# A change to a kernel

A Trainium2 kernel in raw Bass. Each change is traced through the code before it is run; then its result is given, and at the end why.

## The inputs

From the reference program:

~~~python
kernel_name = 'mk_dlrm_tower_d1_rec_r8_9862b5'
~~~

The reference program's inputs, by name, type and shape:

~~~text
dense_ctx: float32 [2048, 16]
ids: int32 [2048, 27]
tbl_0: float32 [125000, 128]
tbl_1: float32 [12500, 128]
tbl_2: float32 [12500, 128]
tbl_3: float32 [1250, 128]
tbl_4: float32 [1000, 128]
tbl_5: float32 [1000, 128]
tbl_6: float32 [12500, 128]
tbl_7: float32 [1000, 128]
tbl_8: float32 [12500, 128]
tbl_9: float32 [12500, 128]
tbl_10: float32 [1250, 128]
tbl_11: float32 [1000, 128]
tbl_12: float32 [1250, 128]
tbl_13: float32 [1000, 128]
tbl_14: float32 [1250, 128]
tbl_15: float32 [12500, 128]
tbl_16: float32 [1000, 128]
tbl_17: float32 [12500, 128]
tbl_18: float32 [1000, 128]
tbl_19: float32 [1250, 128]
tbl_20: float32 [1250, 128]
tbl_21: float32 [1000, 128]
tbl_22: float32 [1000, 128]
tbl_23: float32 [1000, 128]
tbl_24: float32 [1250, 128]
tbl_25: float32 [1000, 128]
tbl_26: float32 [1000, 128]
W_top1: float32 [367, 512]
b_top1: float32 [512]
W_top2: float32 [512, 256]
b_top2: float32 [256]
W_top3: float32 [256, 1]
~~~

## The kernel

This version passes the check below. Parts that the changes do not touch are left out, as marked.

~~~python
import concourse.bass as bass
from concourse import mybir
from collections import namedtuple
from contextlib import ExitStack
BATCH = 2048
FEATURES = 27
TABLE_ROWS = [125000, 12500, 12500, 1250, 1000, 1000, 12500, 1000, 12500, 12500, 1250, 1000, 1250, 1000, 1250, 12500,
              1000, 12500, 1000, 1250, 1250, 1000, 1000, 1000, 1250, 1000, 1000]
DIM = 128
DENSE = 16
HIDDEN1 = 512
HIDDEN2 = 256
P = 128
N_LOOKUP = 11
LOOKUP_ROWS = min(TABLE_ROWS)
LOOKUP = [f for f in range(FEATURES) if TABLE_ROWS[f] == LOOKUP_ROWS][:N_LOOKUP]
GATHER = [f for f in range(FEATURES) if f not in LOOKUP]
PART_ROWS = 8
LOOKUP_PARTS = LOOKUP_ROWS // PART_ROWS
EVEN_PARTS = LOOKUP_PARTS // 16 * 16
TABLE_LOADS = 2 * 16
ORDER = GATHER + LOOKUP
CHUNK = 256
N_CHUNKS = BATCH // CHUNK
GROUP = 4
LANE = CHUNK // GROUP
HALVES = CHUNK // P
PER_TILE = 2
TILES = GROUP // PER_TILE
TILE_COLS = P // TILES
COLS = PER_TILE * FEATURES
FIRSTS = FEATURES - 1
FIRST_COLS = PER_TILE * FIRSTS
HALF_LANE = LANE // HALVES
DIST = (FEATURES - 1) // 2
N_TILES = (9, 9, 8)
K_TILES = len(N_TILES)
PAIR_ROWS = N_TILES[0] * DIST
LAST = FEATURES - 1
DIAGONAL = FEATURES + 1
PAIR_RUNS = ((0, 0, 1, N_TILES[0], DIST), (1, 0, N_TILES[0] * DIAGONAL + 1, N_TILES[1], DIST),
# ... lines 42 to 45 left out
DENSE_ROWS = (P - PAIR_ROWS, DENSE - (P - PAIR_ROWS), 0)
K_ROWS = tuple(PAIR_ROWS + d for d in DENSE_ROWS)
SLOT_SIZES = (4, 4, 4, 4)
SLOTS = [list(range(sum(SLOT_SIZES[:g]), sum(SLOT_SIZES[:g + 1]))) for g in range(len(SLOT_SIZES))]
N_GATHERS = HALVES * len(SLOTS)
T_PER_BANK = 8
N_GRAMS = LANE // T_PER_BANK
HALF_GRAMS = N_GRAMS // HALVES
GRAM_BANKS = 2
UNIT_ROWS = 2
UNITS_PER_TABLE = PART_ROWS // UNIT_ROWS
N_UNITS = N_LOOKUP * UNITS_PER_TABLE
UNIT_RING = 4
TABLES_PER_PART = 2
ID_PARTS = -(-N_LOOKUP // TABLES_PER_PART)
PART_TABLES = [list(range(N_LOOKUP))[part * TABLES_PER_PART:(part + 1) * TABLES_PER_PART] for part in range(ID_PARTS)]
UNITS_PER_PART = TABLES_PER_PART * UNITS_PER_TABLE
FIRST_LOOKUP = 8
EXTRA = list(range(len(GATHER) + FIRST_LOOKUP, FEATURES))
FIRST_UNITS = FIRST_LOOKUP * UNITS_PER_TABLE
FIRST_PARTS = FIRST_LOOKUP // TABLES_PER_PART
LATE_PART = 4
LOOKUP_BANKS = 2
GATHER_BANKS = 2
STAGES = 4
TABLES_AHEAD = 2
FIRST_GATHERS = 0.2
EARLY_UNITS = 28
GRAMS_FROM, GRAMS_TO = 0.08, (0.64, 0.94)
SPLIT_FROM, SPLIT_TO = 0.25, 0.60
LAYERS = ("layer1", "layer2", "layer3")
LAYERS_AT = (0.66, 0.80, 0.92)
Tower = namedtuple("Tower", ["z", "h1", "h2", "y"])
def merged(*timed):
    return [event for at, event in sorted((pair for events in timed for pair in events), key=lambda pair: pair[0])]
def spread(events, first=0.0, end=1.0, offset=0.5):
    return [(first + (end - first) * (n + offset) / len(events), event) for n, event in enumerate(events)]
def grams_of(c, h):
    return [("gram", c, h * HALF_GRAMS + b) for b in range(HALF_GRAMS)]
def gathers_of(c, h):
    return [("gather", c, h * len(SLOTS) + g) for g in range(len(SLOTS))]
def splits_of(c):
    return [("split", c, k) for k in range(K_TILES)]
def layers_of(c):
    return [(layer, c, None) for layer in LAYERS]
def units_before(c):
    return 0 if isinstance(c, int) and c == 0 else c * N_UNITS - (N_UNITS - FIRST_UNITS)
def lookups_before(c):
    return 0 if isinstance(c, int) and c == 0 else c * N_LOOKUP - (N_LOOKUP - FIRST_LOOKUP - HALVES)
def lookup_bank(c, p, k):
    return k % LOOKUP_BANKS if isinstance(c, int) and c == 0 else (lookups_before(1) + (p - 1) * N_LOOKUP + k) % LOOKUP_BANKS
def ids_loads(c, part):
    return c + 1 if part < FIRST_PARTS else c
def first_order():
    order = merged(spread([("unit", 0, u) for u in range(FIRST_UNITS)]), spread(gathers_of(0, 0), FIRST_GATHERS, 1.0))
    return order + [("extra", 0, h) for h in range(HALVES)]
def half_order(c, h):
    if h == 1:
        return merged(spread([("unit", c + 1, u) for u in range(EARLY_UNITS)]), spread(gathers_of(c, 1), offset=0.6),
                      spread(grams_of(c, 0), GRAMS_FROM, GRAMS_TO[h]))
    events = [spread([("unit", c, u) for u in range(EARLY_UNITS, N_UNITS)]), spread(gathers_of(c, 0), offset=0.6),
              spread(grams_of(c - 1, 1), GRAMS_FROM, GRAMS_TO[h])]
    if c > 1:
        events.append(spread(splits_of(c - 2), SPLIT_FROM, SPLIT_TO))
        events.append(list(zip(LAYERS_AT, layers_of(c - 2))))
    return merged(*events)
def last_order():
    c = N_CHUNKS - 1
    order = merged(spread(gathers_of(c, 1), offset=0.9), spread(grams_of(c, 0), 0.0, 0.4),
                   spread(splits_of(c - 1), 0.45, 0.9))
    first, *others = layers_of(c - 1)
    order += grams_of(c, 1) + [("store", c, 1), first, ("load", c, None)] + others
    return order + splits_of(c) + layers_of(c)
def dlrm_tower(nc, dense_t, ids, lookup_ids, tables, w1, b1, w2, b2, w3, y_out):
    fp32, fp32r, i32 = mybir.dt.float32, mybir.dt.float32r, mybir.dt.int32
    ALU, ACT = mybir.AluOpType, mybir.ActivationFunctionType
    o1_tiles, o2_tiles = HIDDEN1 // P, HIDDEN2 // P
    LAYER_BANKS = 2
    TILES_PER_BANK = o1_tiles // LAYER_BANKS
    with ExitStack() as ctx:
        def sbuf(name, shape, dt=fp32):
            return ctx.enter_context(nc.sbuf_tensor(name, shape, dt))
        def psum(name):
            return ctx.enter_context(nc.psum_tensor(name, [P, 512], fp32))
        def semaphore(name):
            return ctx.enter_context(nc.semaphore(name))
        x_dram = nc.dram_tensor("gram_dram", [2, FIRSTS, FEATURES, GROUP, LANE], fp32, kind="Internal").ap()
        identity = sbuf("identity", [P, P])
# ... lines 134 to 142 left out
        gram = [sbuf(f"gram{h}", [P, FEATURES, PER_TILE, HALF_LANE]) for h in range(HALVES)]
# ... lines 144 to 146 left out
        z_hi = sbuf("z_hi", [P, K_TILES, CHUNK], fp32r)
        z_lo = sbuf("z_lo", [P, K_TILES, CHUNK], fp32r)
        w1_hi = sbuf("w1_hi", [P, K_TILES, HIDDEN1], fp32r)
        w1_lo = sbuf("w1_lo", [P, K_TILES, HIDDEN1], fp32r)
        STAGE_COLS = STAGES * PART_ROWS * DIM
        w1_flat = emb[1][:, :, :, :].rearrange("p t f s -> p (t f s)")[:, STAGE_COLS:STAGE_COLS + K_TILES * HIDDEN1]
        w1_sb = w1_flat.rearrange("p (k o) -> p k o", k=K_TILES)
        w2_sb = sbuf("w2_sb", [P, o1_tiles, HIDDEN2])
        w3_sb = sbuf("w3_sb", [P, o2_tiles])
        b1_sb = sbuf("b1_sb", [P, o1_tiles])
        b2_sb = sbuf("b2_sb", [P, o2_tiles])
        h1_rest = sbuf("h1_rest", [P, o1_tiles - K_TILES, CHUNK])
        h2_first = sbuf("h2_first", [P, CHUNK])
        spare = emb[0][:, :, :, :].rearrange("p t f s -> p (t f s)").rearrange("p (k b) -> p k b", b=CHUNK)
        def tower(z_sb, h1_more, h2_one):
            h1_sb = [z_sb[:, k, :] for k in range(K_TILES)] + [h1_more[:, k, :] for k in range(o1_tiles - K_TILES)]
            return Tower(z_sb, h1_sb, [h2_one, h1_sb[0]], h1_more[0:1, 0, :])
        usual = tower(z[:, :, :], h1_rest[:, :, :], h2_first[:, :])
        final = tower(spare[:, 0:K_TILES, :], spare[:, K_TILES:o1_tiles, :], spare[:, o1_tiles, :])
        gather_ps = [psum(f"gather_ps{i}") for i in range(GATHER_BANKS)]
        extra_ps = [psum(f"lookup_ps{i}") for i in range(LOOKUP_BANKS)]
        lookup_ps = [bank[:, 0:CHUNK] for bank in extra_ps]
        gram_ps = [psum(f"gram_ps{i}") for i in range(GRAM_BANKS)]
        layer_ps = [psum(f"layer_ps{i}") for i in range(LAYER_BANKS)]
        w1_in = semaphore("w1_in")
        weights_in = semaphore("weights_in")
        ident_zero = semaphore("ident_zero")
        consts_ready = semaphore("consts_ready")
        row_number_ready = semaphore("row_number_ready")
        stage_in = [semaphore(f"stage_in{i}") for i in range(STAGES)]
        table_hi_ready = semaphore("table_hi_ready")
        table_lo_ready = semaphore("table_lo_ready")
        index_ready = [semaphore(f"index_ready{p}") for p in range(2)]
        rows_in = [semaphore(f"rows_in{k}") for k in range(N_GATHERS)]
        extra_in = [semaphore(f"extra_in{h}") for h in range(HALVES)]
        extra_done = semaphore("extra_done")
        transposed = semaphore("transposed")
        gather_out = semaphore("gather_out")
        ids_ready = [semaphore(f"ids_ready{part}") for part in range(ID_PARTS)]
        unit_ready = semaphore("unit_ready")
        unit_free = semaphore("unit_free")
        lookup_out = semaphore("lookup_out")
        gram_cleared = semaphore("gram_cleared")
        gram_full = semaphore("gram_full")
        gram_out = semaphore("gram_out")
        x_written = [semaphore(f"x_written{h}") for h in range(HALVES)]
        z_ready = semaphore("z_ready")
        final_z_ready = semaphore("final_z_ready")
        z_cleared = semaphore("z_cleared")
        z_hi_ready = semaphore("z_hi_ready")
        z_split = semaphore("z_split")
        w1_hi_ready = semaphore("w1_hi_ready")
        w1_split = semaphore("w1_split")
        l1_full = semaphore("l1_full")
        h1_ready = semaphore("h1_ready")
        l2_full = semaphore("l2_full")
        h2_ready = semaphore("h2_ready")
        l3_full = semaphore("l3_full")
        y_ready = semaphore("y_ready")
        y_stored = semaphore("y_stored")
        sp_passed = semaphore("sp_passed")
        pool_passed = semaphore("pool_passed")
        act_passed = semaphore("act_passed")
        ROWS_FREE = N_GATHERS
        GATHER_FREE = GATHER_BANKS
        LOOKUP_FREE = LOOKUP_BANKS
        GRAM_FREE = GRAM_BANKS
        DMA_FREE = 16
        L1_FREE = LAYER_BANKS
# ... lines 216 to 218 left out
        WEIGHT_LOADS = 16 * 4
        X_WRITES = 16 * GROUP
        Z_READS = 16 * (len(PAIR_RUNS) + 2)
        SP_SAMPLES, ACT_SAMPLES = (0, 1), (2, 3)
        SP_RUNS, ACT_RUNS = (0, 1, 3), (2, 4, 5)
        def settle(engine):
            passed = {nc.sync: sp_passed, nc.gpsimd: pool_passed, nc.scalar: act_passed}
            engine.sem_inc(passed[engine], 1)
        def copy_grams(b):
            src = gram_ps[b % GRAM_BANKS][:, 0:T_PER_BANK * COLS].rearrange("m (t n s) -> m n s t", s=PER_TILE, n=FEATURES)
            h, t = b // HALF_GRAMS, b % HALF_GRAMS * T_PER_BANK
            nc.scalar.copy(gram[h][:, :, :, t:t + T_PER_BANK], src).then_inc(gram_out, 1)
        def stage(i):
            flat = emb[1][:, :, :, :].rearrange("p t f s -> p (t f s)")
            return flat[0:LOOKUP_PARTS, i * PART_ROWS * DIM:(i + 1) * PART_ROWS * DIM]
        first_steps = half_order(0, 1) + half_order(1, 0)
        loop_steps = [event for c in (1, 2) for event in half_order(c, 1) + half_order(c + 1, 0)]
        def store_sample(engine, p, h, s):
            t_half = slice(h * HALF_LANE, (h + 1) * HALF_LANE)
            tile, of_tile = divmod(s, PER_TILE)
            first = tile * TILE_COLS + of_tile
            engine.dma_start(x_dram[p, :, :, s, t_half], gram[h][first:first + FIRST_COLS - of_tile:PER_TILE, :, of_tile, :]
                             ).then_inc(x_written[h], 16)
        def load_pairs(engine, p, k, to, ready):
            tile, row, first, n, dist = PAIR_RUNS[k]
            base = p * FIRSTS * FEATURES * CHUNK + first * CHUNK
            if dist is None:
                runs, rows_in_run = [[FEATURES * CHUNK, n]], 1
            else:
                runs, rows_in_run = [[DIAGONAL * CHUNK, n]] + ([[CHUNK, dist]] if dist > 1 else []), dist
            src = bass.AP(x_dram.tensor, base, runs + [[1, CHUNK]])
            engine.dma_start(to.z[row:row + n * rows_in_run, tile, :], src).then_inc(ready, 16)
        block = ctx.enter_context(nc.Block())
        @block.sync
        def _(sp):
# ... lines 254 to 256 left out
            def load_index(c, p):
                sp.dma_start(index[p][:, :, :].rearrange("p h f -> p (h f)"), ids[bass.ds(c * P, P), :]).then_inc(index_ready[p], 16)
            def load_ids(c, part):
                columns = slice(PART_TABLES[part][0] * CHUNK, (PART_TABLES[part][-1] + 1) * CHUNK)
                src = lookup_ids[bass.ds(c, 1), columns].rearrange("c b -> (c b)")
                sp.dma_start(ids_all[part][:, :, :].rearrange("p k b -> p (k b)"), src.partition_broadcast(P)
                             ).then_inc(ids_ready[part], 16)
            def load_table(k):
                src = tables[LOOKUP[k]].rearrange("(p r) d -> p (r d)", r=PART_ROWS)
                for part in (slice(0, EVEN_PARTS), slice(EVEN_PARTS, LOOKUP_PARTS)):
                    sp.dma_start(stage(k % STAGES)[part, :], src[part, :]).then_inc(stage_in[k % STAGES], 16)
            def prefetch_ids(c, part):
                sp.wait_ge(unit_ready, units_before(c - 1) + (PART_TABLES[part][-1] + 1) * UNITS_PER_TABLE)
                settle(sp)
                load_ids(c, part)
            def prefetch_index(c, p):
                sp.wait_ge(transposed, (c - 1) * N_GATHERS + ROWS_FREE)
                settle(sp)
                load_index(c, p)
            def load_dense(c, to, ready):
                sp.dma_start(to.z[PAIR_ROWS:K_ROWS[0], 0, :],
                             dense_t[0:DENSE_ROWS[0], bass.ds(c * CHUNK, CHUNK)]).then_inc(ready, 16)
                sp.dma_start(to.z[PAIR_ROWS:K_ROWS[1], 1, :],
                             dense_t[DENSE_ROWS[0]:DENSE, bass.ds(c * CHUNK, CHUNK)]).then_inc(ready, 16)
            def load_z(c, p):
                sp.wait_ge(l3_full, c + L3_FREE)
                settle(sp)
                load_dense(c, usual, z_ready)
                for h in range(HALVES):
                    sp.wait_ge(x_written[h], (c + 1) * X_WRITES + DMA_FREE)
                settle(sp)
                for k in range(len(PAIR_RUNS)):
                    load_pairs(sp, p, k, usual, z_ready)
            def store_grams(c, p, h, samples=range(GROUP)):
                sp.wait_ge(gram_out, c * N_GRAMS + (h + 1) * HALF_GRAMS + GRAM_FREE)
                settle(sp)
                for s in samples:
                    store_sample(sp, p, h, s)
# ... lines 295 to 322 left out
            def next_chunk(c, p):
                prefetch_index(c + 2, p)
                for part in range(LATE_PART - 1):
                    prefetch_ids(c + 2, part)
                store_grams(c, p, 0)
                prefetch_ids(c + 2, LATE_PART - 1)
            def step(c, p):
                store_grams(c - 1, 1 - p, 1)
                for part in range(LATE_PART, ID_PARTS):
                    prefetch_ids(c + 1, part)
                load_z(c - 1, 1 - p)
                sp.wait_ge(z_ready, (c - 1) * Z_READS + DMA_FREE)
                next_chunk(c, p)
# ... lines 336 to 341 left out
            load_dense(last, final, final_z_ready)
            load_z(last - 1, 0)
            sp.wait_ge(z_ready, (last - 1) * Z_READS + DMA_FREE)
            store_grams(last, 1, 0)
            store_grams(last, 1, 1, SP_SAMPLES)
            for h in range(HALVES):
                sp.wait_ge(x_written[h], N_CHUNKS * X_WRITES + DMA_FREE)
            for k in SP_RUNS:
                load_pairs(sp, 1, k, final, final_z_ready)
            for part in range(LATE_PART):
                sp.wait_ge(ids_ready[part], ids_loads(N_CHUNKS, part) * 16)
            sp.wait_ge(index_ready[N_CHUNKS % 2], (N_CHUNKS // 2 + 1) * 16)
            sp.wait_ge(y_stored, 16 * N_CHUNKS + DMA_FREE)
        @block.gpsimd
        def _(pool):
            def gather_extra(h):
                pool.wait_ge(z_cleared, 1)
                settle(pool)
                for j, n in enumerate(EXTRA):
                    pool.indirect_dma_start(
                        extra_rows[h][:, j * DIM:(j + 1) * DIM], None, tables[ORDER[n]],
                        bass.IndirectOffsetOnAxis(index[0][:, h, ORDER[n]:ORDER[n] + 1], 0)).then_inc(extra_in[h], 16)
            def gathers(c, p, use, extras=()):
                pool.wait_ge(index_ready[p], (use + 1) * 16)
                settle(pool)
                for k in range(N_GATHERS):
                    h, g = divmod(k, len(SLOTS))
                    if g == 0 and h in extras:
                        gather_extra(h)
                    pool.wait_ge(transposed, c * N_GATHERS + k + 1)
                    settle(pool)
                    for j, n in enumerate(SLOTS[g]):
                        f = ORDER[n]
                        pool.indirect_dma_start(
                            rows[k][:, j * DIM:(j + 1) * DIM], None, tables[f],
                            bass.IndirectOffsetOnAxis(index[p][:, h, f:f + 1], 0)).then_inc(rows_in[k], 16)
            nc.gpsimd.iota(row_number_int[:, :], [[1, PART_ROWS]], base=0, channel_multiplier=PART_ROWS
                           ).then_inc(consts_ready, 1)
            nc.gpsimd.memset(identity[:, :], 0.0).then_inc(ident_zero, 1)
            pool.wait_ge(ident_zero, 1)
            nc.gpsimd.affine_select(out=identity[:, :], in_=identity[:, :], compare_op=ALU.not_equal, fill=1.0,
                                    base=0, pattern=[[-1, P]], channel_multiplier=1).then_inc(consts_ready, 1)
            gathers(0, 0, 0, range(HALVES))
            gathers(1, 1, 0)
            for i in range(N_CHUNKS // 2 - 1):
                gathers(i * 2 + 2, 0, i + 1)
                gathers(i * 2 + 3, 1, i + 1)
        @block.tensor
        def _(pe):
# ... lines 391 to 402 left out
            def lookup_unit(c, p, u):
                k, part = divmod(u, UNITS_PER_TABLE)
                if part == 0:
                    pe.wait_ge(lookup_out, lookups_before(c) + k + 1)
                pe.wait_ge(unit_ready, units_before(c) + u + 1)
                for r in range(UNIT_ROWS):
                    row = part * UNIT_ROWS + r
                    for table in (table_hi, table_lo):
                        last = nc.tensor.matmul(lookup_ps[lookup_bank(c, p, k)], table[:, k, row, :],
                                                one_hot[u % UNIT_RING][:, r, :],
                                                start=(row == 0 and table is table_hi),
                                                stop=(row == PART_ROWS - 1 and table is table_lo))
                last.then_inc(unit_free, 1)
            def extra(h):
                pe.wait_ge(extra_in[h], 16 * len(EXTRA))
                pe.wait_ge(lookup_out, FIRST_LOOKUP + h + 1)
                for j in range(len(EXTRA)):
                    last = nc.tensor.transpose(extra_ps[h][:, j * P:(j + 1) * P],
                                               extra_rows[h][:, j * DIM:(j + 1) * DIM], identity[:, :])
                last.then_inc(extra_done, 1)
            def gram_bank(c, p, b):
# ... lines 424 to 428 left out
                for t in range(T_PER_BANK):
                    for tile in range(TILES):
                        group = emb[p][:, (b * T_PER_BANK + t) * TILES + tile, :, :].rearrange("d f s -> d (f s)")
                        columns = slice(tile * TILE_COLS, tile * TILE_COLS + FIRST_COLS)
                        last = nc.tensor.matmul(gram_ps[b % GRAM_BANKS][columns, t * COLS:(t + 1) * COLS],
                                                group[:, 0:FIRST_COLS], group, start=True, stop=True)
                last.then_inc(gram_full, 1)
            def layer1(c, to):
                pe.wait_ge(y_ready, c + 1)
                for bank in range(LAYER_BANKS):
                    for j in range(TILES_PER_BANK):
                        o = bank * TILES_PER_BANK + j
                        halves = ((w1_hi, z_hi), (w1_hi, z_lo), (w1_lo, z_hi))
                        products = [(k, w_half, z_half) for k in range(K_TILES) for w_half, z_half in halves]
                        for n, (k, w_half, z_half) in enumerate(products):
                            if o == 0 and n % len(halves) == 0:
                                pe.wait_ge(z_split, c * K_TILES + k + 1)
                            last = nc.tensor.matmul(layer_ps[bank][:, j * CHUNK:(j + 1) * CHUNK],
                                                    w_half[0:K_ROWS[k], k, o * P:(o + 1) * P],
                                                    z_half[0:K_ROWS[k], k, :],
                                                    start=(n == 0), stop=(n == len(products) - 1))
                    last.then_inc(l1_full, 1)
            def layer2(c, to):
                for o in range(o2_tiles):
                    for k in range(o1_tiles):
                        if o == 0 and k % TILES_PER_BANK == 0:
                            pe.wait_ge(h1_ready, c * LAYER_BANKS + k // TILES_PER_BANK + 1)
                        last = nc.tensor.matmul(layer_ps[o][:, 0:CHUNK], w2_sb[:, k, o * P:(o + 1) * P], to.h1[k],
                                                start=(k == 0), stop=(k == o1_tiles - 1))
                    last.then_inc(l2_full, 1)
            def layer3(c, to):
                for k in range(o2_tiles):
                    pe.wait_ge(h2_ready, c * o2_tiles + k + 1)
                    last = nc.tensor.matmul(layer_ps[0][0:1, 0:CHUNK], w3_sb[:, k:k + 1], to.h2[k],
                                            start=(k == 0), stop=(k == o2_tiles - 1))
                last.then_inc(l3_full, 1)
            def run(c0, p0, order):
                for what, c, k in order:
                    if what == "gram":
                        gram_bank(c0 + c, (p0 + c) % 2, k)
                    elif what == "gather":
                        gather(c0 + c, k)
                    elif what == "unit":
                        lookup_unit(c0 + c, (p0 + c) % 2, k)
                    elif what == "layer1":
                        layer1(c0 + c, final if c == N_CHUNKS - 1 else usual)
                    elif what == "layer2":
                        layer2(c0 + c, final if c == N_CHUNKS - 1 else usual)
                    elif what == "layer3":
                        layer3(c0 + c, final if c == N_CHUNKS - 1 else usual)
            pe.wait_ge(consts_ready, 2)
            for what, c, k in first_order():
                if what == "gather":
# ... lines 482 to 500 left out
        def _(act):
# ... lines 502 to 513 left out
            def copy_lookup(c, p, k):
                if isinstance(c, int) and (c, k) == (1, 0):
                    act.wait_ge(table_lo_ready, N_LOOKUP)
                    act.wait_ge(w1_split, 1)
                act.wait_ge(unit_free, units_before(c) + (k + 1) * UNITS_PER_TABLE + UNIT_RING)
                src = lookup_ps[lookup_bank(c, p, k)].rearrange("d (t s) -> d t s", s=PER_TILE)
                nc.scalar.activation(emb[p][:, :, len(GATHER) + k, :], src, ACT.Copy).then_inc(lookup_out, 1)
            def copy_extra(h):
                act.wait_ge(extra_done, h + 1)
                dst = emb[0][:, h * P // PER_TILE:(h + 1) * P // PER_TILE, EXTRA[0]:EXTRA[-1] + 1, :]
                src = extra_ps[h][:, 0:len(EXTRA) * P].rearrange("d (f t s) -> d t f s", f=len(EXTRA), s=PER_TILE)
                nc.scalar.activation(dst, src, ACT.Copy).then_inc(lookup_out, 1)
            def split_high(c, k, to, ready, reads):
                if k == 0:
                    act.wait_ge(ready, reads)
                    act.wait_ge(l1_full, c * LAYER_BANKS + L1_FREE)
                nc.scalar.activation(z_hi[:, k, :], to.z[:, k, :], ACT.Copy).then_inc(z_hi_ready, 1)
            def store_last():
                act.wait_ge(gram_out, N_CHUNKS * N_GRAMS + GRAM_FREE)
                for s in ACT_SAMPLES:
                    store_sample(act, 1, 1, s)
            def load_last():
                for h in range(HALVES):
                    act.wait_ge(x_written[h], N_CHUNKS * X_WRITES + DMA_FREE)
                for k in ACT_RUNS:
                    load_pairs(act, 1, k, final, final_z_ready)
            def relu1(c, to):
                if to is usual:
                    act.wait_ge(y_stored, c * 16 + DMA_FREE)
                for bank in range(LAYER_BANKS):
                    act.wait_ge(l1_full, c * LAYER_BANKS + bank + 1 + L1_FREE)
                    for j in range(TILES_PER_BANK):
                        o = bank * TILES_PER_BANK + j
                        last = nc.scalar.activation(to.h1[o], layer_ps[bank][:, j * CHUNK:(j + 1) * CHUNK],
                                                    ACT.Relu, bias=b1_sb[:, o:o + 1])
                    last.then_inc(h1_ready, 1)
            def relu2(c, to):
                for o in range(o2_tiles):
                    act.wait_ge(l2_full, c * o2_tiles + o + 1)
                    nc.scalar.activation(to.h2[o], layer_ps[o][:, 0:CHUNK], ACT.Relu, bias=b2_sb[:, o:o + 1]
                                         ).then_inc(h2_ready, 1)
            def copy_y(c, to):
                act.wait_ge(l3_full, c + 1 + L3_FREE)
                nc.scalar.activation(to.y, layer_ps[0][0:1, 0:CHUNK], ACT.Copy).then_inc(y_ready, 1)
                act.wait_ge(y_ready, c + 2)
                settle(act)
                act.dma_start(y_out[bass.ds(c * CHUNK, CHUNK), :].rearrange("b o -> o b"),
                              to.y).then_inc(y_stored, 16)
            def run(c0, p0, order):
                for what, c, k in order:
                    if what == "gram":
                        if k % HALF_GRAMS == 0 and c > 0:
                            act.wait_ge(x_written[k // HALF_GRAMS], (c0 + c) * X_WRITES + DMA_FREE)
                        act.wait_ge(gram_full, (c0 + c) * N_GRAMS + k + 1)
                        copy_grams(k)
                    elif what == "gather":
                        copy_gather(c0 + c, (p0 + c) % 2, k)
                    elif what == "unit":
                        if k % UNITS_PER_TABLE == UNITS_PER_TABLE - 1:
                            copy_lookup(c0 + c, (p0 + c) % 2, k // UNITS_PER_TABLE)
                    elif what == "split":
                        if c == N_CHUNKS - 1:
                            split_high(c, k, final, final_z_ready, Z_READS)
                        else:
                            split_high(c0 + c, k, usual, z_ready, (c0 + c + 1) * Z_READS + DMA_FREE)
                    elif what == "store":
                        store_last()
                    elif what == "load":
                        load_last()
                    elif what == "layer1":
                        relu1(c0 + c, final if c == N_CHUNKS - 1 else usual)
                    elif what == "layer2":
                        relu2(c0 + c, final if c == N_CHUNKS - 1 else usual)
                    elif what == "layer3":
                        copy_y(c0 + c, final if c == N_CHUNKS - 1 else usual)
            def table_high(k):
                act.wait_ge(stage_in[k % STAGES], (k // STAGES + 1) * TABLE_LOADS)
                nc.scalar.activation(table_hi[:, k, :, :].rearrange("p r d -> p (r d)"), stage(k % STAGES), ACT.Copy
                                     ).then_inc(table_hi_ready, 1)
# ... lines 593 to 617 left out
        def _(dve):
            def make_unit(c, u):
                k, part = divmod(u, UNITS_PER_TABLE)
                if u % UNITS_PER_PART == 0:
                    dve.wait_ge(ids_ready[u // UNITS_PER_PART], ids_loads(c, u // UNITS_PER_PART) * 16)
                dve.wait_ge(unit_free, units_before(c) + u + 1)
                table_ids = ids_all[u // UNITS_PER_PART][0:LOOKUP_PARTS, k % TABLES_PER_PART, :]
                for r in range(UNIT_ROWS):
                    row = part * UNIT_ROWS + r
                    last = nc.vector.tensor_scalar(one_hot[u % UNIT_RING][:, r, :], table_ids,
                                                   row_number[0:LOOKUP_PARTS, row:row + 1], None, ALU.is_equal)
                last.then_inc(unit_ready, 1)
            def table_low(k):
                dve.wait_ge(table_hi_ready, k + 1)
                nc.vector.tensor_tensor(table_lo[:, k, :, :].rearrange("p r d -> p (r d)"), stage(k % STAGES),
                                        table_hi[:, k, :, :].rearrange("p r d -> p (r d)").bitcast(fp32),
                                        ALU.subtract).then_inc(table_lo_ready, 1)
            def split_low(c, k, to):
                dve.wait_ge(z_hi_ready, c * K_TILES + k + 1)
                nc.vector.tensor_tensor(z_lo[:, k, :], to.z[:, k, :], z_hi[:, k, :].bitcast(fp32), ALU.subtract
                                        ).then_inc(z_split, 1)
            def run(c0, order, end=None):
                for what, c, k in order:
                    if what == "unit":
                        ahead, u = divmod(k + UNIT_RING, N_UNITS)
                        if end is None or (c + ahead) * N_UNITS + u < end:
                            make_unit(c0 + c + ahead, u)
                    elif what == "split":
                        split_low(c0 + c, k, final if c == N_CHUNKS - 1 else usual)
            for bank in range(GRAM_BANKS):
                nc.vector.memset(gram_ps[bank][:, :], 0.0).then_inc(gram_cleared, 1)
            nc.vector.memset(z[:, :, :], 0.0).then_inc(z_cleared, 1)
            dve.wait_ge(consts_ready, 1)
            nc.vector.tensor_copy(row_number[:, :], row_number_int[:, :]).then_inc(row_number_ready, 1)
            dve.wait_ge(row_number_ready, 1)
            for k in range(FIRST_LOOKUP):
                if k == TABLES_AHEAD:
                    dve.wait_ge(w1_hi_ready, 1)
                    for n in range(K_TILES):
                        last = nc.vector.tensor_tensor(w1_lo[0:K_ROWS[n], n, :], w1_sb[0:K_ROWS[n], n, :],
                                                       w1_hi[0:K_ROWS[n], n, :].bitcast(fp32), ALU.subtract)
                    last.then_inc(w1_split, 1)
                table_low(k)
                for u in range(k * UNITS_PER_TABLE, (k + 1) * UNITS_PER_TABLE):
                    make_unit(0, u)
            for u in range(UNIT_RING):
                make_unit(1, u)
            for k in range(FIRST_LOOKUP, N_LOOKUP):
                table_low(k)
            run(0, first_steps)
            for i in range(N_CHUNKS // 2 - 1):
                run(i * 2, loop_steps)
            run(0, last_order(), N_CHUNKS * N_UNITS)
def layer1_row_order():
    order, dense = [], FEATURES * (FEATURES - 1) // 2
    for k in range(K_TILES):
        elements = []
        for tile, row, first, n, dist in PAIR_RUNS:
# ... lines 676 to 684 left out
def kernel(**inputs):
# ... lines 686 to 688 left out
    def columns(v):
        return np.ascontiguousarray(np.asarray(v).reshape(-1, P).T)
# ... lines 691 to 708 left out
    aps = {k: nc.dram_tensor(k, v.shape, mybir.dt.from_np(v.dtype), kind="ExternalInput").ap()
           for k, v in arrays.items()}
    y = nc.dram_tensor("y", (BATCH, 1), mybir.dt.float32, kind="ExternalOutput").ap()
# ... lines 712 to 716 left out
~~~

## The check

Each version is built for the chip and then run in the instruction-level simulator with its race detector on. The run must end, and the outputs must be finite and agree with the reference within bounds. A version can fail by a data race, a semaphore race, a deadlock, NaN or inf, wrong values, a read of memory that it has not written, or a refusal by the build. The simulator fills memory that was never written with NaN and refuses most reads of bytes that still belong to an earlier tile.

## Change 1, to the kernel above

~~~diff
--- before.py
+++ after.py
@@ -75,7 +75,8 @@
 SPLIT_FROM, SPLIT_TO = 0.25, 0.60
 LAYERS = ("layer1", "layer2", "layer3")
 LAYERS_AT = (0.66, 0.80, 0.92)
-Tower = namedtuple("Tower", ["z", "h1", "h2", "y"])
+LAST_CHUNK = N_CHUNKS - 1
+Tower = namedtuple("Tower", ["z", "columns", "h1", "h2", "y", "l1_ps", "l2_ps", "y_ps"])
 def merged(*timed):
     return [event for at, event in sorted((pair for events in timed for pair in events), key=lambda pair: pair[0])]
 def spread(events, first=0.0, end=1.0, offset=0.5):
@@ -113,9 +114,10 @@
     c = N_CHUNKS - 1
     order = merged(spread(gathers_of(c, 1), offset=0.9), spread(grams_of(c, 0), 0.0, 0.4),
                    spread(splits_of(c - 1), 0.45, 0.9))
-    first, *others = layers_of(c - 1)
-    order += grams_of(c, 1) + [("store", c, 1), first, ("load", c, None)] + others
-    return order + splits_of(c) + layers_of(c)
+    before = layers_of(c - 1)
+    order += grams_of(c, 1) + [("store", c, 1), before[0], ("load", c, 1)] + splits_of(c)
+    order += [event for pair in zip(before[1:] + [None], layers_of(c)) for event in pair[::-1] if event is not None]
+    return order + splits_of(c + 1) + layers_of(c + 1)
 def dlrm_tower(nc, dense_t, ids, lookup_ids, tables, w1, b1, w2, b2, w3, y_out):
     fp32, fp32r, i32 = mybir.dt.float32, mybir.dt.float32r, mybir.dt.int32
     ALU, ACT = mybir.AluOpType, mybir.ActivationFunctionType
@@ -130,6 +132,7 @@
         def semaphore(name):
             return ctx.enter_context(nc.semaphore(name))
         x_dram = nc.dram_tensor("gram_dram", [2, FIRSTS, FEATURES, GROUP, LANE], fp32, kind="Internal").ap()
+        last_x = x_dram[LAST_CHUNK % 2, :, :, :, :].rearrange("m n s t -> m n (s t)").rearrange("m n (h s t) -> m n h s t", h=HALVES, s=GROUP)
         identity = sbuf("identity", [P, P])
         index = [sbuf(f"index{p}", [P, HALVES, FEATURES], i32) for p in range(2)]
         rows = [sbuf(f"rows{i}", [P, len(SLOTS[i % len(SLOTS)]) * DIM]) for i in range(N_GATHERS)]
@@ -158,16 +161,28 @@
         h1_rest = sbuf("h1_rest", [P, o1_tiles - K_TILES, CHUNK])
         h2_first = sbuf("h2_first", [P, CHUNK])
         spare = emb[0][:, :, :, :].rearrange("p t f s -> p (t f s)").rearrange("p (k b) -> p k b", b=CHUNK)
-        def tower(z_sb, h1_more, h2_one):
-            h1_sb = [z_sb[:, k, :] for k in range(K_TILES)] + [h1_more[:, k, :] for k in range(o1_tiles - K_TILES)]
-            return Tower(z_sb, h1_sb, [h2_one, h1_sb[0]], h1_more[0:1, 0, :])
-        usual = tower(z[:, :, :], h1_rest[:, :, :], h2_first[:, :])
-        final = tower(spare[:, 0:K_TILES, :], spare[:, K_TILES:o1_tiles, :], spare[:, o1_tiles, :])
+        Y_TILES = 4
+        Y_STEP = P // Y_TILES
         gather_ps = [psum(f"gather_ps{i}") for i in range(GATHER_BANKS)]
         extra_ps = [psum(f"lookup_ps{i}") for i in range(LOOKUP_BANKS)]
         lookup_ps = [bank[:, 0:CHUNK] for bank in extra_ps]
         gram_ps = [psum(f"gram_ps{i}") for i in range(GRAM_BANKS)]
         layer_ps = [psum(f"layer_ps{i}") for i in range(LAYER_BANKS)]
+        def tower(z_sb, h1_more, h2_one, columns, l1_ps, l2_ps, y_ps):
+            n = columns.stop - columns.start
+            h1_sb = [z_sb[:, k, columns] for k in range(K_TILES)] + [h1_more[:, k, columns] for k in range(o1_tiles - K_TILES)]
+            return Tower(z_sb, columns, h1_sb, [h2_one[:, columns], h1_sb[0]], h1_sb[K_TILES][:, 0:n // Y_TILES],
+                         l1_ps, l2_ps, y_ps)
+        def final_tower(h):
+            out = [extra_ps[h][:, o * P:(o + 1) * P] for o in range(o1_tiles)]
+            return tower(spare[:, 0:K_TILES, :], spare[:, K_TILES:o1_tiles, :], spare[:, o1_tiles, :],
+                         slice(h * P, (h + 1) * P), out, out[0:o2_tiles], extra_ps[h])
+        usual = tower(z[:, :, :], h1_rest[:, :, :], h2_first[:, :], slice(0, CHUNK),
+                      [layer_ps[o // TILES_PER_BANK][:, o % TILES_PER_BANK * CHUNK:(o % TILES_PER_BANK + 1) * CHUNK]
+                       for o in range(o1_tiles)], [layer_ps[o][:, 0:CHUNK] for o in range(o2_tiles)], layer_ps[0])
+        final = [final_tower(h) for h in range(HALVES)]
+        def tower_of(c):
+            return usual if c < LAST_CHUNK else final[c - LAST_CHUNK]
         w1_in = semaphore("w1_in")
         weights_in = semaphore("weights_in")
         ident_zero = semaphore("ident_zero")
@@ -191,7 +206,7 @@
         gram_out = semaphore("gram_out")
         x_written = [semaphore(f"x_written{h}") for h in range(HALVES)]
         z_ready = semaphore("z_ready")
-        final_z_ready = semaphore("final_z_ready")
+        final_z_ready = [semaphore(f"final_z_ready{h}") for h in range(HALVES)]
         z_cleared = semaphore("z_cleared")
         z_hi_ready = semaphore("z_hi_ready")
         z_split = semaphore("z_split")
@@ -233,21 +248,22 @@
             return flat[0:LOOKUP_PARTS, i * PART_ROWS * DIM:(i + 1) * PART_ROWS * DIM]
         first_steps = half_order(0, 1) + half_order(1, 0)
         loop_steps = [event for c in (1, 2) for event in half_order(c, 1) + half_order(c + 1, 0)]
-        def store_sample(engine, p, h, s):
+        def store_sample(engine, p, h, s, last=False):
             t_half = slice(h * HALF_LANE, (h + 1) * HALF_LANE)
             tile, of_tile = divmod(s, PER_TILE)
             first = tile * TILE_COLS + of_tile
-            engine.dma_start(x_dram[p, :, :, s, t_half], gram[h][first:first + FIRST_COLS - of_tile:PER_TILE, :, of_tile, :]
+            out = last_x[:, :, h, s, :] if last else x_dram[p, :, :, s, t_half]
+            engine.dma_start(out, gram[h][first:first + FIRST_COLS - of_tile:PER_TILE, :, of_tile, :]
                              ).then_inc(x_written[h], 16)
         def load_pairs(engine, p, k, to, ready):
             tile, row, first, n, dist = PAIR_RUNS[k]
-            base = p * FIRSTS * FEATURES * CHUNK + first * CHUNK
+            base = p * FIRSTS * FEATURES * CHUNK + first * CHUNK + to.columns.start
             if dist is None:
                 runs, rows_in_run = [[FEATURES * CHUNK, n]], 1
             else:
                 runs, rows_in_run = [[DIAGONAL * CHUNK, n]] + ([[CHUNK, dist]] if dist > 1 else []), dist
-            src = bass.AP(x_dram.tensor, base, runs + [[1, CHUNK]])
-            engine.dma_start(to.z[row:row + n * rows_in_run, tile, :], src).then_inc(ready, 16)
+            src = bass.AP(x_dram.tensor, base, runs + [[1, to.columns.stop - to.columns.start]])
+            engine.dma_start(to.z[row:row + n * rows_in_run, tile, to.columns], src).then_inc(ready, 16)
         block = ctx.enter_context(nc.Block())
         @block.sync
         def _(sp):
@@ -273,25 +289,29 @@
                 sp.wait_ge(transposed, (c - 1) * N_GATHERS + ROWS_FREE)
                 settle(sp)
                 load_index(c, p)
-            def load_dense(c, to, ready):
-                sp.dma_start(to.z[PAIR_ROWS:K_ROWS[0], 0, :],
-                             dense_t[0:DENSE_ROWS[0], bass.ds(c * CHUNK, CHUNK)]).then_inc(ready, 16)
-                sp.dma_start(to.z[PAIR_ROWS:K_ROWS[1], 1, :],
-                             dense_t[DENSE_ROWS[0]:DENSE, bass.ds(c * CHUNK, CHUNK)]).then_inc(ready, 16)
+            def load_dense(c):
+                src = dense_t[:, bass.ds(c * CHUNK, CHUNK)]
+                sp.dma_start(z[PAIR_ROWS:K_ROWS[0], 0, :], src[0:DENSE_ROWS[0], :]).then_inc(z_ready, 16)
+                sp.dma_start(z[PAIR_ROWS:K_ROWS[1], 1, :], src[DENSE_ROWS[0]:DENSE, :]).then_inc(z_ready, 16)
+            def load_last_dense(h):
+                src = dense_t[:, LAST_CHUNK * CHUNK:N_CHUNKS * CHUNK].rearrange("k (s h t) -> k h s t", s=GROUP, h=HALVES)
+                for k, rows_of in ((0, slice(0, DENSE_ROWS[0])), (1, slice(DENSE_ROWS[0], DENSE))):
+                    to = final[h].z[PAIR_ROWS:K_ROWS[k], k, final[h].columns].rearrange("p (s t) -> p s t", s=GROUP)
+                    sp.dma_start(to, src[rows_of, h, :, :]).then_inc(final_z_ready[h], 16)
             def load_z(c, p):
                 sp.wait_ge(l3_full, c + L3_FREE)
                 settle(sp)
-                load_dense(c, usual, z_ready)
+                load_dense(c)
                 for h in range(HALVES):
                     sp.wait_ge(x_written[h], (c + 1) * X_WRITES + DMA_FREE)
                 settle(sp)
                 for k in range(len(PAIR_RUNS)):
                     load_pairs(sp, p, k, usual, z_ready)
-            def store_grams(c, p, h, samples=range(GROUP)):
+            def store_grams(c, p, h, samples=range(GROUP), last=False):
                 sp.wait_ge(gram_out, c * N_GRAMS + (h + 1) * HALF_GRAMS + GRAM_FREE)
                 settle(sp)
                 for s in samples:
-                    store_sample(sp, p, h, s)
+                    store_sample(sp, p, h, s, last)
             load_index(0, 0)
             load_table(0)
             load_ids(0, 0)
@@ -339,19 +359,22 @@
                 step(i * 2 + 2, 0)
             last = N_CHUNKS - 1
             store_grams(last - 1, 0, 1)
-            load_dense(last, final, final_z_ready)
+            for h in range(HALVES):
+                load_last_dense(h)
             load_z(last - 1, 0)
             sp.wait_ge(z_ready, (last - 1) * Z_READS + DMA_FREE)
-            store_grams(last, 1, 0)
-            store_grams(last, 1, 1, SP_SAMPLES)
-            for h in range(HALVES):
-                sp.wait_ge(x_written[h], N_CHUNKS * X_WRITES + DMA_FREE)
+            store_grams(last, 1, 0, last=True)
+            sp.wait_ge(x_written[0], N_CHUNKS * X_WRITES + DMA_FREE)
+            for k in range(len(PAIR_RUNS)):
+                load_pairs(sp, 1, k, final[0], final_z_ready[0])
+            store_grams(last, 1, 1, SP_SAMPLES, last=True)
+            sp.wait_ge(x_written[1], N_CHUNKS * X_WRITES + DMA_FREE)
             for k in SP_RUNS:
-                load_pairs(sp, 1, k, final, final_z_ready)
+                load_pairs(sp, 1, k, final[1], final_z_ready[1])
             for part in range(LATE_PART):
                 sp.wait_ge(ids_ready[part], ids_loads(N_CHUNKS, part) * 16)
             sp.wait_ge(index_ready[N_CHUNKS % 2], (N_CHUNKS // 2 + 1) * 16)
-            sp.wait_ge(y_stored, 16 * N_CHUNKS + DMA_FREE)
+            sp.wait_ge(y_stored, 16 * (N_CHUNKS + 1) + DMA_FREE)
         @block.gpsimd
         def _(pool):
             def gather_extra(h):
@@ -434,33 +457,37 @@
                                                 group[:, 0:FIRST_COLS], group, start=True, stop=True)
                 last.then_inc(gram_full, 1)
             def layer1(c, to):
-                pe.wait_ge(y_ready, c + 1)
-                for bank in range(LAYER_BANKS):
-                    for j in range(TILES_PER_BANK):
-                        o = bank * TILES_PER_BANK + j
-                        halves = ((w1_hi, z_hi), (w1_hi, z_lo), (w1_lo, z_hi))
-                        products = [(k, w_half, z_half) for k in range(K_TILES) for w_half, z_half in halves]
-                        for n, (k, w_half, z_half) in enumerate(products):
-                            if o == 0 and n % len(halves) == 0:
-                                pe.wait_ge(z_split, c * K_TILES + k + 1)
-                            last = nc.tensor.matmul(layer_ps[bank][:, j * CHUNK:(j + 1) * CHUNK],
-                                                    w_half[0:K_ROWS[k], k, o * P:(o + 1) * P],
-                                                    z_half[0:K_ROWS[k], k, :],
-                                                    start=(n == 0), stop=(n == len(products) - 1))
-                    last.then_inc(l1_full, 1)
+                if to is usual:
+                    pe.wait_ge(y_ready, c + 1)
+                else:
+                    pe.wait_ge(lookup_out, lookups_before(N_CHUNKS) + LOOKUP_FREE)
+                for o in range(o1_tiles):
+                    halves = ((w1_hi, z_hi), (w1_hi, z_lo), (w1_lo, z_hi))
+                    products = [(k, w_half, z_half) for k in range(K_TILES) for w_half, z_half in halves]
+                    for n, (k, w_half, z_half) in enumerate(products):
+                        if o == 0 and n % len(halves) == 0:
+                            pe.wait_ge(z_split, c * K_TILES + k + 1)
+                        last = nc.tensor.matmul(to.l1_ps[o], w_half[0:K_ROWS[k], k, o * P:(o + 1) * P],
+                                                z_half[0:K_ROWS[k], k, to.columns],
+                                                start=(n == 0), stop=(n == len(products) - 1))
+                    if o % TILES_PER_BANK == TILES_PER_BANK - 1:
+                        last.then_inc(l1_full, 1)
             def layer2(c, to):
                 for o in range(o2_tiles):
                     for k in range(o1_tiles):
                         if o == 0 and k % TILES_PER_BANK == 0:
                             pe.wait_ge(h1_ready, c * LAYER_BANKS + k // TILES_PER_BANK + 1)
-                        last = nc.tensor.matmul(layer_ps[o][:, 0:CHUNK], w2_sb[:, k, o * P:(o + 1) * P], to.h1[k],
+                        last = nc.tensor.matmul(to.l2_ps[o], w2_sb[:, k, o * P:(o + 1) * P], to.h1[k],
                                                 start=(k == 0), stop=(k == o1_tiles - 1))
                     last.then_inc(l2_full, 1)
             def layer3(c, to):
+                n = (to.columns.stop - to.columns.start) // Y_TILES
                 for k in range(o2_tiles):
                     pe.wait_ge(h2_ready, c * o2_tiles + k + 1)
-                    last = nc.tensor.matmul(layer_ps[0][0:1, 0:CHUNK], w3_sb[:, k:k + 1], to.h2[k],
-                                            start=(k == 0), stop=(k == o2_tiles - 1))
+                    for j in range(Y_TILES):
+                        last = nc.tensor.matmul(to.y_ps[j * Y_STEP:j * Y_STEP + 1, 0:n], w3_sb[:, k:k + 1],
+                                                to.h2[k][:, j * n:(j + 1) * n],
+                                                start=(k == 0), stop=(k == o2_tiles - 1))
                 last.then_inc(l3_full, 1)
             def run(c0, p0, order):
                 for what, c, k in order:
@@ -471,11 +498,11 @@
                     elif what == "unit":
                         lookup_unit(c0 + c, (p0 + c) % 2, k)
                     elif what == "layer1":
-                        layer1(c0 + c, final if c == N_CHUNKS - 1 else usual)
+                        layer1(c0 + c, tower_of(c0 + c))
                     elif what == "layer2":
-                        layer2(c0 + c, final if c == N_CHUNKS - 1 else usual)
+                        layer2(c0 + c, tower_of(c0 + c))
                     elif what == "layer3":
-                        layer3(c0 + c, final if c == N_CHUNKS - 1 else usual)
+                        layer3(c0 + c, tower_of(c0 + c))
             pe.wait_ge(consts_ready, 2)
             for what, c, k in first_order():
                 if what == "gather":
@@ -526,17 +553,16 @@
             def split_high(c, k, to, ready, reads):
                 if k == 0:
                     act.wait_ge(ready, reads)
-                    act.wait_ge(l1_full, c * LAYER_BANKS + L1_FREE)
-                nc.scalar.activation(z_hi[:, k, :], to.z[:, k, :], ACT.Copy).then_inc(z_hi_ready, 1)
+                    act.wait_ge(l1_full, min(c, LAST_CHUNK) * LAYER_BANKS + L1_FREE)
+                nc.scalar.activation(z_hi[:, k, to.columns], to.z[:, k, to.columns], ACT.Copy).then_inc(z_hi_ready, 1)
             def store_last():
                 act.wait_ge(gram_out, N_CHUNKS * N_GRAMS + GRAM_FREE)
                 for s in ACT_SAMPLES:
-                    store_sample(act, 1, 1, s)
+                    store_sample(act, 1, 1, s, last=True)
             def load_last():
-                for h in range(HALVES):
-                    act.wait_ge(x_written[h], N_CHUNKS * X_WRITES + DMA_FREE)
+                act.wait_ge(x_written[1], N_CHUNKS * X_WRITES + DMA_FREE)
                 for k in ACT_RUNS:
-                    load_pairs(act, 1, k, final, final_z_ready)
+                    load_pairs(act, 1, k, final[1], final_z_ready[1])
             def relu1(c, to):
                 if to is usual:
                     act.wait_ge(y_stored, c * 16 + DMA_FREE)
@@ -544,21 +570,24 @@
                     act.wait_ge(l1_full, c * LAYER_BANKS + bank + 1 + L1_FREE)
                     for j in range(TILES_PER_BANK):
                         o = bank * TILES_PER_BANK + j
-                        last = nc.scalar.activation(to.h1[o], layer_ps[bank][:, j * CHUNK:(j + 1) * CHUNK],
-                                                    ACT.Relu, bias=b1_sb[:, o:o + 1])
+                        last = nc.scalar.activation(to.h1[o], to.l1_ps[o], ACT.Relu, bias=b1_sb[:, o:o + 1])
                     last.then_inc(h1_ready, 1)
             def relu2(c, to):
                 for o in range(o2_tiles):
                     act.wait_ge(l2_full, c * o2_tiles + o + 1)
-                    nc.scalar.activation(to.h2[o], layer_ps[o][:, 0:CHUNK], ACT.Relu, bias=b2_sb[:, o:o + 1]
+                    nc.scalar.activation(to.h2[o], to.l2_ps[o], ACT.Relu, bias=b2_sb[:, o:o + 1]
                                          ).then_inc(h2_ready, 1)
             def copy_y(c, to):
                 act.wait_ge(l3_full, c + 1 + L3_FREE)
-                nc.scalar.activation(to.y, layer_ps[0][0:1, 0:CHUNK], ACT.Copy).then_inc(y_ready, 1)
+                nc.scalar.activation(to.y, to.y_ps[:, 0:(to.columns.stop - to.columns.start) // Y_TILES], ACT.Copy).then_inc(y_ready, 1)
                 act.wait_ge(y_ready, c + 2)
                 settle(act)
-                act.dma_start(y_out[bass.ds(c * CHUNK, CHUNK), :].rearrange("b o -> o b"),
-                              to.y).then_inc(y_stored, 16)
+                if to is usual:
+                    out = y_out[bass.ds(c * CHUNK, CHUNK), :].rearrange("(j b) o -> j (b o)", j=Y_TILES)
+                else:
+                    h, rows_of = c - LAST_CHUNK, y_out[LAST_CHUNK * CHUNK:N_CHUNKS * CHUNK, :]
+                    out = rows_of.rearrange("(j b) o -> j (b o)", j=Y_TILES)[:, h * HALF_LANE:(h + 1) * HALF_LANE]
+                act.dma_start(out, to.y[0:P:Y_STEP, :]).then_inc(y_stored, 16)
             def run(c0, p0, order):
                 for what, c, k in order:
                     if what == "gram":
@@ -572,8 +601,9 @@
                         if k % UNITS_PER_TABLE == UNITS_PER_TABLE - 1:
                             copy_lookup(c0 + c, (p0 + c) % 2, k // UNITS_PER_TABLE)
                     elif what == "split":
-                        if c == N_CHUNKS - 1:
-                            split_high(c, k, final, final_z_ready, Z_READS)
+                        if c0 + c >= LAST_CHUNK:
+                            h = c0 + c - LAST_CHUNK
+                            split_high(c0 + c, k, final[h], final_z_ready[h], Z_READS)
                         else:
                             split_high(c0 + c, k, usual, z_ready, (c0 + c + 1) * Z_READS + DMA_FREE)
                     elif what == "store":
@@ -581,11 +611,11 @@
                     elif what == "load":
                         load_last()
                     elif what == "layer1":
-                        relu1(c0 + c, final if c == N_CHUNKS - 1 else usual)
+                        relu1(c0 + c, tower_of(c0 + c))
                     elif what == "layer2":
-                        relu2(c0 + c, final if c == N_CHUNKS - 1 else usual)
+                        relu2(c0 + c, tower_of(c0 + c))
                     elif what == "layer3":
-                        copy_y(c0 + c, final if c == N_CHUNKS - 1 else usual)
+                        copy_y(c0 + c, tower_of(c0 + c))
             def table_high(k):
                 act.wait_ge(stage_in[k % STAGES], (k // STAGES + 1) * TABLE_LOADS)
                 nc.scalar.activation(table_hi[:, k, :, :].rearrange("p r d -> p (r d)"), stage(k % STAGES), ACT.Copy
@@ -634,7 +664,8 @@
                                         ALU.subtract).then_inc(table_lo_ready, 1)
             def split_low(c, k, to):
                 dve.wait_ge(z_hi_ready, c * K_TILES + k + 1)
-                nc.vector.tensor_tensor(z_lo[:, k, :], to.z[:, k, :], z_hi[:, k, :].bitcast(fp32), ALU.subtract
+                nc.vector.tensor_tensor(z_lo[:, k, to.columns], to.z[:, k, to.columns],
+                                        z_hi[:, k, to.columns].bitcast(fp32), ALU.subtract
                                         ).then_inc(z_split, 1)
             def run(c0, order, end=None):
                 for what, c, k in order:
@@ -643,7 +674,7 @@
                         if end is None or (c + ahead) * N_UNITS + u < end:
                             make_unit(c0 + c + ahead, u)
                     elif what == "split":
-                        split_low(c0 + c, k, final if c == N_CHUNKS - 1 else usual)
+                        split_low(c0 + c, k, tower_of(c0 + c))
             for bank in range(GRAM_BANKS):
                 nc.vector.memset(gram_ps[bank][:, :], 0.0).then_inc(gram_cleared, 1)
             nc.vector.memset(z[:, :, :], 0.0).then_inc(z_cleared, 1)
~~~

### Trace

1. The diff, in order.
 - `Tower` gains `columns`, `l1_ps`, `l2_ps`, `y_ps`; `LAST_CHUNK` = 7.
 - `last_order` splits the last chunk into towers 7 and 8 (one per half) and interleaves 7 with chunk 6.
 - `last_x` is an h-major view of `x_dram[1]`.
 - `final[h]` uses columns h*128..h*128+127 of `spare` and puts every layer output in `extra_ps[h]`.
 - `final_z_ready` becomes two semaphores.
 - `store_sample`, `load_pairs`, `load_last_dense` and the SP tail work by half.
 - `layer1/2/3`, `relu1/2`, `copy_y` and the splits take shapes and banks from `to`; y is spread over partitions 0, 32, 64, 96.
 - The `y_stored` total becomes 16*9 + 16.

2. Order in the tail. `before` = layers of 6. The list is layer1(6), load, split(7), then `pair[::-1]` gives layer1(7), layer2(6), layer2(7), layer3(6), layer3(7), then split(8) and layers(8). PE and ACT walk the same list, so `l1_full`, `h1_ready`, `l2_full`, `h2_ready`, `l3_full` and `y_ready` still rise by chunk number. No counter is incremented out of order.

3. z_hi reuse. `split_high(7)` waits for `l1_full` at 7*2+2 = 16, which is met after layer1 of chunks 0..6 (14, with the free count 2). Layer1(6) has then read all of z_hi. For c=8, `min` gives 16 again. Is that too weak? Tower 8 writes columns 128..255, tower 7 reads 0..127. Disjoint. z_lo is written after `z_hi_ready`, so it inherits the order.

4. DRAM layout. `last_x` at (m,n,h,s,t) is m*6912 + n*256 + h*128 + s*32 + t. `load_pairs` adds `to.columns.start` = h*128 and reads 128 values. Same bytes. The old layout mixed halves, so could half 0 overwrite values chunk 5 still needs? SP waits for `z_ready` at 6*Z_READS+16 before `store_grams(last, 1, 0, last=True)`, which covers the reads of chunks 0..5. Half 0 loads follow `x_written[0]` at 8*64+16 and half 1 loads `x_written[1]` at the same value; each reads its own half only.

5. Final z. Each half gets two dense loads and six pair runs: 8*16 = Z_READS = 128. Half 1 splits as runs 0,1,3 on SP and 2,4,5 on ACT. Dense column s*64+h*32+t goes to s*32+t of its half, matching `last_x`. The target is emb[0], whose last grams (chunk 6) are complete by the wait inside `store_grams(last - 1, 0, 1)`.

6. Lookup banks as layer output. `lookups_before(8)` = 88-1 = 87, being 8 + 2 extras + 77. The wait for 87+2 means every copy out of both banks has finished. `extra_ps[h]` is [128,512]; four 128-column outputs fill it exactly: 2 KiB, one bank.

7. Layer3. Four outputs of one partition at 0, 32, 64, 96, width n = 64 (usual) or 32 (final). Could a `start` at j=1 destroy j=0's sum? The Trainium skill's PSUM page puts the zero region at bank × written quadrants; these are four different quadrants, so k=1 still adds. The starts are legal column-tile positions. `copy_y` reads all 128 partitions: are the other rows unwritten? `l2_ps[0]` covers those columns in both towers and was written by layer2, so they are finite. Only rows 0:P:32 go out. For j, usual rows j*64.., final rows j*64 + h*32..: both match the batch order.

8. y storage. Usual y is `h1_rest[:,0,0:64]`; layer2 has read it by `l3_full`, and the next relu1 waits for `y_stored`. Final y sits in tile 3 of its own half. SP's end wait of 160 equals 9 stores plus 16.

9. Bank ownership inside a final tower, first layer. Usual: `l1_ps` puts o=0,1 in `layer_ps[0]`, o=2,3 in `layer_ps[1]`, so after the first `l1_full` PE writes one bank and ACT reads the other. Final: `out = [extra_ps[h][:, o * P:(o + 1) * P] ...]` puts all four in ONE bank. Run c=7: PE finishes o=1 and does `last.then_inc(l1_full, 1)`, bringing it to 17. It proceeds without a wait to o=2, nine matmuls into columns 256..383, then o=3. ACT's `relu1` waits for 7*2+0+1+2 = 17 and reads `to.l1_ps[0]`, columns 0..127, all partitions. Is there anything that holds PE back? The only waits in `layer1` are `lookup_out` at entry and `z_split` when `o == 0`. Neither concerns relu1. Nothing holds ACT until 18 for o=0,1 either. So a PE write and an ACT read of the same bank and all four quadrants are unordered, and both become ready at the same increment.

10. Is the disjointness of columns enough? The bytes do not overlap. But the Trainium skill's PSUM page says that two engines on one bank × quadrant at once raise PSUM_COLLISION even at disjoint columns, and asks for guarding by bank. Eighteen matmuls of 128 columns remain when ACT starts, so an overlap is to be expected.

11. The same pattern further on. `layer2` starts writing `out[0]` after only the first h1 increment, while relu1 may read out[2], out[3] in that bank. During o=1 of layer2, `relu2` reads `l2_ps[0]`. Layer3 k=0 writes after `h2_ready` at c*2+1 while relu2 o=1 reads `l2_ps[1]`, again in `extra_ps[h]`. For tower 8 the bank is `extra_ps[1]` with nothing interleaved, so all of these apply.

12. Numerical effect of the shared bank. Each o's group is complete before the next `start`, so cleared bits do no harm to values; bytes are also ordered: layer2 o=0 overwrites out[0] after relu1 read it, and o=1 comes after both h1 increments. A checker by bytes alone would find nothing here.

13. Deadlock. ACT runs `store_last`, relu1(6), `load_last`; SP stores its half 1 samples after half 0's loads, needing nothing from those. PE's layer2(6) needs relu1(6) only, already behind ACT. No cycle. The omitted lines (partly copy_gather, gather, gram_bank, kernel) are not touched by the change.

14. Weighing. Layouts, counts and semaphore order close. The finding is the unguarded bank shared by PE writes and ACT reads in `final[h]`, first met at layer1(7) and likely on any schedule. The forecast is a data race of the bank-conflict kind; the doubt is whether the detector works by bank rather than by bytes.

Verdict before the run: it fails with a data race (chance of passing: 36 in 100).

### Result

The version failed with a data race.

~~~text
PsumBankConflict: PSUM bank conflict (core 0): Activation READ(lookup_ps0) and the earlier PE WRITE(lookup_ps0) both use PSUM bank 2, partitions 0-31, and nothing orders them: the earlier instruction is PE instruction #3030 and engine Activation is only synchronized with PE instructions through #3012.
Prior Instruction I-5184 :  PE Matmult out=[dt.float32@lookup_ps0_set+384:[[512, 128], [1, 128]]] in=[dt.float32r@z_hi_set+512:[[768, 117], [1, 128]], dt.float32r@w1_lo_set+1408:[[1536, 117], [1, 128]]] start_tensor_calc=False stop_tensor_calc=True tile_size=(128, 128) tile_position=(0, 0)  update:S[l1_full]++1
Current Instruction I-5916 : ACT Activation wait:S[l1_full]>=17 out=[dt.float32@emb0_set:[[6912, 128], [1, 128]]] in=[dt.float32@lookup_ps0_set:[[512, 128], [1, 128]], dt.float32@b1_sb_set:[[4, 128], [1, 1]], 1, 0] func=ActivationFunctionType.Relu 
~~~

## Trying a fix

Step 9 found it: the relu1 read waiting for `l1_full`>=17 meets PE's later write at `lookup_ps0` columns 384..511, since `final_tower` packs four outputs into `extra_ps[h]`. Alternating over both lookup banks, as `usual` does with `layer_ps`, also mends the pairs of step 11.

~~~diff
--- before.py
+++ after.py
@@ -175,7 +175,8 @@
                          l1_ps, l2_ps, y_ps)
         def final_tower(h):
-            out = [extra_ps[h][:, o * P:(o + 1) * P] for o in range(o1_tiles)]
+            out = [extra_ps[o // TILES_PER_BANK][:, o % TILES_PER_BANK * P:(o % TILES_PER_BANK + 1) * P]
+                   for o in range(o1_tiles)]
             return tower(spare[:, 0:K_TILES, :], spare[:, K_TILES:o1_tiles, :], spare[:, o1_tiles, :],
-                         slice(h * P, (h + 1) * P), out, out[0:o2_tiles], extra_ps[h])
+                         slice(h * P, (h + 1) * P), out, [extra_ps[o][:, 0:P] for o in range(o2_tiles)], extra_ps[0])
         usual = tower(z[:, :, :], h1_rest[:, :, :], h2_first[:, :], slice(0, CHUNK),
                       [layer_ps[o // TILES_PER_BANK][:, o % TILES_PER_BANK * CHUNK:(o % TILES_PER_BANK + 1) * CHUNK]
~~~

The existing `l1_full`, `h1_ready`, `l2_full` and `h2_ready` waits now separate PE and ACT by bank in both final towers. The new risk is that tower 8 reuses tower 7's banks. Its first `z_split` wait depends on `split_high(8)`, which ACT runs after `copy_y(7)` and its `y_ready` wait, so the reuse is ordered. All lookup copies are awaited at entry. A tail fault hidden behind the first stop remains the main doubt. Chance of passing: 88 in 100.

The patched version passed the check.

The run confirms that dealing the four outputs over two banks cures the fault with no new wait; the patched version was not run on a chip. Both final towers now share both lookup banks. The printed order makes that reuse safe, since ACT runs `split_high(8)` after `copy_y(7)`, but an earlier start of tower 8 would need another wait. Keeping one bank with waits in `layer1`, `layer2`, `relu1`, `relu2` and `layer3` would add more order.

## Why change 1 failed

The deciding rule comes from the message and the Trainium skill's PSUM page: two engines on one bank and partition quadrant must be ordered, even at disjoint columns. Before the change, o=0,1 lay in `layer_ps[0]` and o=2,3 in `layer_ps[1]`, so each increment of `l1_full` handed over a whole bank.

On a chip. Where the accesses overlap, the page gives PSUM_COLLISION (status 1004) and mostly wrong data for the reader. No chip run is shown.

The trace in hindsight. The forecast was right. Steps 9 and 10 decided it, and both hold. The result settles the doubt in step 14: for two engines in PSUM the detector works by bank and partition quadrant, not by bytes. The further pairs in step 11 went unreported, as the run stopped at the first conflict. The patched version has none of them, since each final tower uses two banks under the same waits. Step 13 sets the left-out lines aside without seeing them.

To carry over. When matmul outputs are repacked into fewer PSUM banks, check what each semaphore increment leaves unordered: if PE may keep writing the bank and partition quadrant that ACT has been released to read, disjoint columns do not help. Another bank, another quadrant or a wait does.
